# A change to a kernel

A Trainium2 kernel in raw Bass. Each change is traced through the code before it is run; then its result is given, and at the end why.

## The inputs

From the reference program:

~~~python
kernel_name = 'mk_flamingo_gated_d1_seqx_r4_b91f9f'
~~~

The reference program's inputs, by name, type and shape:

~~~text
x: float32 [4, 512, 512]
ctx_2048: float32 [4, 512, 512]
mask_Bx1xS2_ff0: float32 [4, 1, 512]
g_xattn: float32 [1]
g_ffn: float32 [1]
L0_ffn_U: float32 [8, 512, 64]
L0_ffn_V: float32 [8, 64, 512]
L0_ffn_W1: float32 [512, 512]
L0_ffn_b1: float32 [512]
L0_ffn_W2: float32 [512, 8]
L0_ffn_b2: float32 [8]
~~~

## The kernel

This version passes the check below. Lines that stand in the diff are not repeated here, as marked.

~~~python
from contextlib import ExitStack
import concourse.bass as bass
# ... lines 3 to 13 stand in the diff
AMAX_LEAST = 1e-12
# ... lines 15 to 21 stand in the diff
def gated_block(nc, x_in, ctx_in, mask_in, g_xattn, g_ffn, U_in, V_in, W1_in, b1_in, W2_in, b2_in, out):
    B, S, D = x_in.shape
    K, _, R = U_in.shape
    KR = K * R
    T = S // P
    C = D // P
    E = KR // P
    assert T == C == E == 4 and D == KR == 512 and ctx_in.shape[1] == D
    W = T * D
    HW = W // 2
    with ExitStack() as stack:
        def sb(name, shape, dt=F32):
            return stack.enter_context(nc.sbuf_tensor(name, shape, dt))
        def sem(name):
            return stack.enter_context(nc.semaphore(name))
        x = sb("x", [P, B * T, D])
        xn = sb("xn", [P, B, W])
        cx = sb("cx", [P, B, W])
# ... lines 40 to 59 stand in the diff
        b2 = sb("b2", [P, K])
        gates = sb("gates", [P, 2])
# ... lines 62 to 67 stand in the diff
        ve = sb("ve", [P, B + 1, T])
        root = sb("root", [P, B + 1, T])
# ... lines 70 to 85 stand in the diff
        top = sb("top", [P, T])
        low = sb("low", [P, T, K])
        ex = sb("ex", [P, T, K])
        tot = sb("tot", [P, T])
        rtot = sb("rtot", [P, T])
        alpha = sb("alpha", [P, T, K])
# ... lines 92 to 98 stand in the diff
            return turn[(T + t) % 3][:, :].rearrange("p (c s) -> p c s", s=P)
        def turn_y(t):
            return turn[(2 * T + t) % 3][:, :].rearrange("p (c s) -> p c s", s=P)
        x_loaded = [sem(f"x_loaded{b}") for b in range(B)]
# ... lines 103 to 117 stand in the diff
        root_ready = sem("root_ready")
# ... lines 119 to 129 stand in the diff
        xqT_ready = sem("xqT_ready")
        attn_ready = sem("attn_ready")
        x1_ready = sem("x1_ready")
        y_ready = sem("y_ready")
        y_turned = sem("y_turned")
        y_hi_ready = sem("y_hi_ready")
        y_lo_ready = sem("y_lo_ready")
        h_ready = sem("h_ready")
        relu_ready = sem("relu_ready")
        logits_ready = sem("logits_ready")
        low_ready = sem("low_ready")
        ex_ready = sem("ex_ready")
        vy_ready = sem("vy_ready")
        z_ready = sem("z_ready")
        z_turned = sem("z_turned")
        z_hi_ready = sem("z_hi_ready")
        z_lo_ready = sem("z_lo_ready")
        o_ready = sem("o_ready")
        result_ready = sem("result_ready")
        dve_done = sem("dve_done")
        block = stack.enter_context(nc.Block())
        @block.sync
        def _(sp):
            def load_x(b):
                sp.dma_start(x[:, b * T:(b + 1) * T, :],
                             x_in[b].rearrange("(t p) d -> p t d", p=P)).then_inc(x_loaded[b], 16)
# ... lines 156 to 173 stand in the diff
                    sp.dma_start(out[b, t * P:(t + 1) * P, :], x[:, b * T + t, :]).then_inc(out_stored, 16)
            sp.wait_ge(out_stored, 16 * B * T)
        @block.gpsimd
# ... lines 177 to 182 stand in the diff
                nc.gpsimd.affine_select(out=m[:, :], in_=m[:, :], compare_op=ALU.not_equal, fill=1.0, base=0,
                                        pattern=[[-1, P]], channel_multiplier=1).then_inc(consts_ready, 1)
            pool.wait_ge(consts_ready, 2)
            def inverse_root(n, slot):
# ... lines 187 to 216 stand in the diff
                inverse_root(B + b, B)
        @block.scalar
        def _(act):
            act.dma_start(gates[:, 0:1], g_xattn.unsqueeze(0).to_broadcast([P, 1])).then_inc(small_loaded, 16)
            act.dma_start(gates[:, 1:2], g_ffn.unsqueeze(0).to_broadcast([P, 1])).then_inc(small_loaded, 16)
            act.dma_start(b2[:, :], b2_in.unsqueeze(0).to_broadcast([P, K])).then_inc(small_loaded, 16)
# ... lines 223 to 231 stand in the diff
                for t in range(T):
# ... lines 233 to 263 stand in the diff
                act.wait_ge(ln_ready, B + b + 1)
                for t in range(T):
                    nc.scalar.activation(y[:, t, :], x[:, b * T + t, :], ACT.Identity,
                                         bias=nmr[:, B, t:t + 1], scale=rstd[:, B, t:t + 1]).then_inc(y_ready, 1)
            def hi_y(b):
                for t in range(T):
# ... lines 270 to 277 stand in the diff
            def exp_low(b):
                act.wait_ge(low_ready, b + 1)
                nc.scalar.activation(ex[:, :, :], low[:, :, :], ACT.Exp).then_inc(ex_ready, 1)
            def hi_z(b):
                for t in range(T):
# ... lines 283 to 307 stand in the diff
            done = [0]
            def link(ins):
                done[0] += 1
# ... lines 311 to 320 stand in the diff
                moments_end(slot)
            def moments_end(slot):
                for t in range(T):
                    join(T - 1)
                    link(v.bn_aggr(mv[:, slot, t, :], bn[:, t, :]))
                join()
                v.tensor_scalar(ve[:, slot, :], mv[:, slot, :, 1], LN_EPS, None, ALU.add).then_inc(var_ready, 1)
            def norms(n, slot):
                dve.wait_ge(root_ready, n + 1)
                dve.wait_ge(var_ready, n + 1)
                link(v.tensor_tensor(newt[:, :], root[:, slot, :], root[:, slot, :], ALU.mult))
                join()
                link(v.tensor_tensor(newt[:, :], newt[:, :], ve[:, slot, :], ALU.mult))
                join()
                link(v.tensor_scalar(newt[:, :], newt[:, :], -0.5, 1.5, ALU.mult, ALU.add))
                join()
                link(v.tensor_tensor(rstd[:, slot, :], root[:, slot, :], newt[:, :], ALU.mult))
                join()
                v.scalar_tensor_tensor(nmr[:, slot, :], mv[:, slot, :, 0], -1.0, rstd[:, slot, :],
                                       ALU.mult, ALU.mult).then_inc(ln_ready, 1)
            def x_max(b):
                dve.wait_ge(xn_ready, b + 1)
                link(v.tensor_reduce(amax[:, 0, b:b + 1], xn[:, b, :], AX.X, ALU.max, apply_absolute_value=True))
# ... lines 344 to 366 stand in the diff
                     .then_inc(ready, 1)
            xq2 = xq[:, :, :].rearrange("p t d -> p (t d)")
# ... lines 369 to 382 stand in the diff
                dve.wait_ge(x1_ready, T * b + t + 1)
                link(v.bn_stats(bn[:, t, :], xt))
            def lo_y(b, t):
                dve.wait_ge(y_hi_ready, T * b + t + 1)
                here = slice(t * P, (t + 1) * P)
                v.tensor_tensor(yT_lo[:, :, here], turn_y(t), yT_hi[:, :, here], ALU.subtract)\
                 .then_inc(y_lo_ready, 1)
            def softmax_down(b):
                dve.wait_ge(logits_ready, b + 1)
                lg = logits[:, 0:T * K].rearrange("p (t k) -> p t k", k=K)
                link(v.tensor_tensor(logit[:, :, :], lg, b2[:, :].unsqueeze(1).to_broadcast([P, T, K]), ALU.add))
                join()
                link(v.tensor_reduce(top[:, :], logit[:, :, :], AX.X, ALU.max))
                join()
                v.tensor_tensor(low[:, :, :], logit[:, :, :], top[:, :].unsqueeze(2).to_broadcast([P, T, K]),
                                ALU.subtract).then_inc(low_ready, 1)
            def softmax_up(b):
                dve.wait_ge(ex_ready, b + 1)
                link(v.tensor_reduce(tot[:, :], ex[:, :, :], AX.X, ALU.add))
                join()
                link(v.reciprocal(rtot[:, :], tot[:, :]))
                join()
                link(v.tensor_tensor(alpha[:, :, :], ex[:, :, :], rtot[:, :].unsqueeze(2).to_broadcast([P, T, K]),
                                     ALU.mult))
                join()
            def weigh(b, t):
                dve.wait_ge(vy_ready, T * b + t + 1)
                if t == 0:
                    dve.wait_ge(z_turned, T * b)
                v.scalar_tensor_tensor(z[:, t, :].rearrange("p (k r) -> p k r", r=R),
                                       prod[t][:, :].rearrange("p (k r) -> p k r", r=R), Z_DOWN,
                                       alpha[:, t, :].unsqueeze(2).to_broadcast([P, K, R]),
                                       ALU.mult, ALU.mult).then_inc(z_ready, 1)
            def lo_z(b, t):
                dve.wait_ge(z_hi_ready, T * b + t + 1)
                here = slice(t * P, (t + 1) * P)
                v.tensor_tensor(zT_lo[:, :, here], turn_z(t), zT_hi[:, :, here], ALU.subtract)\
                 .then_inc(z_lo_ready, 1)
            def add_ffn(b, t):
                dve.wait_ge(o_ready, T * b + t + 1)
# ... lines 423 to 442 stand in the diff
            link(v.reciprocal(wup[:, :], wpow[:, :]))
# ... lines 444 to 484 stand in the diff
                    quantise_x(b + 1)
                softmax_down(b)
                if ahead:
                    quantise_ctx(b + 1, (0,))
                softmax_up(b)
# ... lines 490 to 515 stand in the diff
            mm, transpose = nc.tensor.matmul, nc.tensor.transpose
            def turn_tile(dst, src, eye):
# ... lines 518 to 543 stand in the diff
                    elif b:
                        pe.wait_ge(y_lo_ready, T * (b - 1) + t + 2)
                    turn_tile(turn_x(t), xq[:, t, :], ident16[:, :]).then_inc(xq_turned, 1)
            def attend(b, t):
                if t == 0:
                    pe.wait_ge(cq_ready, 2 * b + 2)
                if b:
                    pe.wait_ge(z_ready, T * (b - 1) + t + 1)
                pe.wait_ge(xqT_ready, T * b + t + 1)
                for c in range(C):
                    last = mm(prod[t][:, :], xqT[:, c, t * P:(t + 1) * P], cq[:, c, :],
                              start=(c == 0), stop=(c == C - 1))
                last.then_inc(attn_ready, 1)
            def turn_y1(b, t):
                pe.wait_ge(y_ready, T * b + t + 1)
                if t == 3:
                    pe.wait_ge(y_lo_ready, T * b + 1)
                elif b:
                    pe.wait_ge(z_lo_ready, T * (b - 1) + t + 2)
                turn_tile(turn_y(t), y[:, t, :], ident[:, :]).then_inc(y_turned, 1)
            def hidden(b):
                pe.wait_ge(y_lo_ready, T * b + T)
                for e in range(C):
                    if b:
                        pe.wait_ge(result_ready, T * (b - 1) + e + 1)
# ... lines 569 to 588 stand in the diff
                    pe.wait_ge(z_lo_ready, T * b + 1)
                elif ahead:
                    pe.wait_ge(xqT_ready, T * (b + 1) + t + 2)
                turn_tile(turn_z(t), z[:, t, :], ident[:, :]).then_inc(z_turned, 1)
            def o_products(b, t, ahead):
                pe.wait_ge(z_lo_ready, T * b + t + 1)
                if ahead:
                    pe.wait_ge(x1_ready, T * (b + 1) + t + 1)
# ... lines 597 to 634 stand in the diff
_INS = ["x", "ctx_2048", "mask_Bx1xS2_ff0", "g_xattn", "g_ffn", "L0_ffn_U", "L0_ffn_V", "L0_ffn_W1", "L0_ffn_b1",
        "L0_ffn_W2", "L0_ffn_b2"]
def kernel(**inputs):
    import numpy as np
    import concourse.bacc as bacc
    from concourse.bass_utils import run_bass_kernel_spmd
    nc = bacc.Bacc("TRN2", target_bir_lowering=False, num_devices=1)
    arrays, args = {}, []
    for name in _INS:
        a = np.ascontiguousarray(inputs[name])
        arrays[f"in_{name}"] = a
        args.append(nc.dram_tensor(f"in_{name}", a.shape, mybir.dt.from_np(a.dtype), kind="ExternalInput").ap())
    out = nc.dram_tensor("out", arrays["in_x"].shape, F32, kind="ExternalOutput").ap()
    gated_block(nc, *args, out)
    result = run_bass_kernel_spmd(nc, [arrays], core_ids=[0])
    return result.results[0]["out"]
~~~

## The check

Each version is built for the chip and then run in the instruction-level simulator with its race detector on. The run must end, and the outputs must be finite and agree with the reference within bounds. A version can fail by a data race, a semaphore race, a deadlock, NaN or inf, wrong values, a read of memory that it has not written, or a refusal by the build. The simulator fills memory that was never written with NaN and refuses most reads of bytes that still belong to an earlier tile. The race detector takes semaphore waits and drains, with what follows from them, as order. Queue order serves between TensorE's matmuls and transposes, except in the row-tile case below; on another engine it does not order a compute instruction's write after an earlier compute instruction's read, whatever the distance. It also counts as data races, when nothing orders them, two engines on one PSUM bank and 32-partition quadrant, reads included; two matmuls from different row tiles of one tiling mode into one bank and quadrant; and two Pool instructions in which different Q7 cores both read or both write the same 16 partitions, the cores being counted from each operand's start partition. A wait on an engine's compute instruction covers its earlier compute instructions. Most reads of SBUF or PSUM bytes last written under another tensor's name are refused, padding included.

## Change 1, to the kernel above

~~~diff
--- before.py
+++ after.py
@@ -3,11 +3,12 @@
 from concourse import mybir
 F32 = mybir.dt.float32
 F16 = mybir.dt.float16
+BF16 = mybir.dt.bfloat16
+U16 = mybir.dt.uint16
 U32 = mybir.dt.uint32
 ALU = mybir.AluOpType
 ACT = mybir.ActivationFunctionType
 AX = mybir.AxisListType
-ABSMAX = bass.bass_isa.ReduceOp.absmax
 P = 128
 FP8_MAX = 448.0
 FP8_LEAST = 2.0 ** -6
@@ -15,7 +16,8 @@
 LN_EPS = 1e-5
 KEEP4 = 2.0 ** 20
 EXPONENT = 0x7F800000
-HALF = 0x00400000
+EXPONENT16 = 0x7F80
+HALF16 = 0x0040
 WEIGHT_TOP = 2.0 ** 14
 WEIGHT_LEAST = 2.0 ** -100
 Z_DOWN = 2.0 ** -9
@@ -40,20 +42,22 @@
         xq = sb("xq", [P, T, D], F16)
         cq = sb("cq", [P, C, D], F16)
         xqT = sb("xqT", [P, C, S], F16)
-        magic = sb("magic", [P, 2, HW])
+        magic = sb("magic", [P, 2, W], BF16)
         shifted = sb("shifted", [P, 2, HW])
         y = sb("y", [P, T, D])
         yT_hi = sb("yT_hi", [P, C, S], F16)
         yT_lo = sb("yT_lo", [P, C, S], F16)
         hT = sb("hT", [P, C, S])
         z = sb("z", [P, T, KR])
-        zT_hi = sb("zT_hi", [P, E, S], F16)
-        zT_lo = sb("zT_lo", [P, E, S], F16)
+        zT = sb("zT", [P, 2, E, S], F16)
+        zT_hi, zT_lo = zT[:, 0], zT[:, 1]
         W1_hi, W1_lo = sb("W1_hi", [P, C, D], F16), sb("W1_lo", [P, C, D], F16)
         VT_hi, VT_lo = sb("VT_hi", [P, C, KR], F16), sb("VT_lo", [P, C, KR], F16)
         UT_hi, UT_lo = sb("UT_hi", [P, E, D], F16), sb("UT_lo", [P, E, D], F16)
-        W1_raw, V_raw, U_raw = hT, z, y
-        U_raw4 = U_raw[:, :, :].rearrange("p c (k r) -> p c k r", r=R)
+        W1_raw, V_raw, VT32 = hT[:, :, :], z[:, :, :], z[:, :, :]
+        U_raw = zT[:, :, :, :].rearrange("p a e s -> p (a e s)").bitcast(F32).rearrange("p (c q) -> p c q", q=KR)
+        U_raw4 = U_raw.rearrange("p c (k r) -> p c k r", r=R)
+        UT32 = xn[:, 0, :].rearrange("p (e d) -> p e d", d=D)
         tmask = sb("tmask", [P, B, D])
         W2 = sb("W2", [P, C, K])
         b1 = sb("b1", [P, C])
@@ -62,6 +66,7 @@
         tgates = sb("tgates", [P, 2])
         ident = sb("ident", [P, P])
         ident16 = sb("ident16", [P, P], F16)
+        ones = sb("ones", [3, P])
         minus_half = sb("minus_half", [P, T])
         bn = sb("bn", [P, T, 6])
         mv = sb("mv", [P, B + 1, T, 2])
@@ -70,16 +75,20 @@
         newt = sb("newt", [P, T])
         rstd = sb("rstd", [P, B + 1, T])
         nmr = sb("nmr", [P, B + 1, T])
-        wmax = sb("wmax", [P, 3])
-        wall = sb("wall", [P, 3])
+        wsum = sb("wsum", [P, 3])
+        wtop = sb("wtop", [3, 1])
+        wdiag = sb("wdiag", [3, 3])
         wpow = sb("wpow", [P, 3])
         wup = sb("wup", [P, 3])
         wdown = sb("wdown", [P, 3])
         amax = sb("amax", [P, 2, B])
         amax2 = sb("amax2", [P, 2])
+        atop = sb("atop", [2, 1])
+        adiag = sb("adiag", [2, 2])
         aall = sb("aall", [P, 2])
         qrec = sb("qrec", [P, 2])
         qscale = sb("qscale", [P, 2])
+        qscale20 = sb("qscale20", [P, 2])
         undo_a = sb("undo_a", [P, 1])
         undo_o = sb("undo_o", [P, 1])
         logit = sb("logit", [P, T, K])
@@ -92,7 +101,7 @@
         prod = [stack.enter_context(nc.psum_tensor(f"prod{t}", [P, 512], F32)) for t in range(4)]
         turn = [stack.enter_context(nc.psum_tensor(f"turn{n}", [P, 512], F32)) for n in range(3)]
         logits = stack.enter_context(nc.psum_tensor("logits", [P, 512], F32))
-        banks8 = [*prod, *turn, logits]
+        top_turned, top_all = logits[:, 0:P], logits[:, P:2 * P]
         def turn_x(t):
             return turn[t % 3][:, :].bitcast(F16)[:, 0:D].rearrange("p (c s) -> p c s", s=P)
         def turn_z(t):
@@ -103,15 +112,20 @@
         ctx_loaded = [sem(f"ctx_loaded{b}") for b in range(B)]
         w_loaded = [sem(f"w_loaded{n}") for n in range(3)]
         small_loaded = sem("small_loaded")
+        mask_loaded = sem("mask_loaded")
         out_stored = sem("out_stored")
         consts_ready = sem("consts_ready")
         ones_laid = sem("ones_laid")
         gates_ready = sem("gates_ready")
-        wmax_ready = sem("wmax_ready")
+        w_summed = sem("w_summed")
+        wtop_turned = sem("wtop_turned")
+        wdiag_ready = sem("wdiag_ready")
         wall_ready = sem("wall_ready")
         wscale_ready = sem("wscale_ready")
-        w_turned = sem("w_turned")
-        w_scaled = sem("w_scaled")
+        v_turned = sem("v_turned")
+        v_out = sem("v_out")
+        u_turned = sem("u_turned")
+        u_out = sem("u_out")
         w_hi_ready = sem("w_hi_ready")
         w_lo_ready = sem("w_lo_ready")
         var_ready = sem("var_ready")
@@ -119,11 +133,14 @@
         ln_ready = sem("ln_ready")
         xn_ready = sem("xn_ready")
         amax_ready = sem("amax_ready")
+        atop_turned = sem("atop_turned")
+        adiag_ready = sem("adiag_ready")
         aall_ready = sem("aall_ready")
         mask_added = sem("mask_added")
         tmask_ready = sem("tmask_ready")
         qscale_ready = sem("qscale_ready")
-        scaled_ready = sem("scaled_ready")
+        x_scaled = sem("x_scaled")
+        ctx_scaled = sem("ctx_scaled")
         xq_ready = sem("xq_ready")
         cq_ready = sem("cq_ready")
         xq_turned = sem("xq_turned")
@@ -156,18 +173,17 @@
             def load_ctx(b):
                 sp.dma_start(cx[:, b, :].rearrange("p (c n) -> p c n", n=D),
                              ctx_in[b].rearrange("(c p) n -> p c n", p=P)).then_inc(ctx_loaded[b], 16)
-            sp.dma_start(W1_raw[:, :, :], W1_in.rearrange("(c p) e -> p c e", p=P)).then_inc(w_loaded[0], 16)
-            load_x(0)
-            sp.dma_start(V_raw[:, :, :], V_in.rearrange("k r d -> (k r) d").rearrange("(e p) d -> p e d", p=P))\
+            for b in range(B):
+                load_x(b)
+                load_ctx(b)
+            sp.dma_start(W1_raw, W1_in.rearrange("(c p) e -> p c e", p=P)).then_inc(w_loaded[0], 16)
+            sp.dma_start(V_raw, V_in.rearrange("k r d -> (k r) d").rearrange("(e p) d -> p e d", p=P))\
               .then_inc(w_loaded[1], 16)
-            load_x(1)
+            sp.dma_start(tmask[:, :, :].rearrange("p b d -> p (b d)"),
+                         mask_in.rearrange("b o d -> o (b d)").to_broadcast([P, B * D])).then_inc(mask_loaded, 16)
             for c in range(C):
                 sp.dma_start(U_raw4[:, c], U_in[:, c * P:(c + 1) * P, :].rearrange("k p r -> p k r"))\
                   .then_inc(w_loaded[2], 16)
-            for b in range(2, B):
-                load_x(b)
-            for b in range(B):
-                load_ctx(b)
             for b in range(B):
                 for t in range(T):
                     sp.wait_ge(result_ready, T * b + t + 1)
@@ -177,6 +193,7 @@
         def _(pool):
             for m in (ident, ident16):
                 nc.gpsimd.memset(m[:, :], 0.0).then_inc(ones_laid, 1)
+            nc.gpsimd.memset(ones[:, :], 1.0)
             nc.gpsimd.memset(minus_half[:, :], -0.5)
             pool.wait_ge(ones_laid, 2)
             for m in (ident, ident16):
@@ -187,30 +204,19 @@
                 pool.wait_ge(var_ready, n + 1)
                 nc.gpsimd.tensor_tensor(root[:, slot, :], ve[:, slot, :], minus_half[:, :], ALU.pow)\
                   .then_inc(root_ready, 1)
-            def lo_part(n, lo, scaled, hi):
-                pool.wait_ge(w_hi_ready, n + 1)
-                nc.gpsimd.tensor_tensor(lo, scaled, hi, ALU.subtract).then_inc(w_lo_ready, 1)
             def add_mask(b):
                 pool.wait_ge(xn_ready, b + 1)
-                xb = x[:, b * T:(b + 1) * T, :]
-                nc.gpsimd.tensor_tensor(xb, xb, tmask[:, b:b + 1, :].to_broadcast([P, T, D]), ALU.add)\
-                  .then_inc(mask_added, 1)
-            inverse_root(0, 0)
-            inverse_root(1, 1)
-            pool.wait_ge(wmax_ready, 3)
-            nc.gpsimd.partition_all_reduce(wall[:, :], wmax[:, :], P, ABSMAX).then_inc(wall_ready, 1)
-            inverse_root(2, 2)
+                for t in range(T):
+                    xt = x[:, b * T + t, :]
+                    nc.gpsimd.tensor_tensor(xt, xt, tmask[:, b, :], ALU.add).then_inc(mask_added, 1)
+            for b in range(B):
+                inverse_root(b, b)
             pool.wait_ge(gates_ready, 1)
+            pool.wait_ge(mask_loaded, 16)
             nc.gpsimd.tensor_scalar(tmask[:, :, :], tmask[:, :, :], tgates[:, 0:1], 1.0, ALU.mult, ALU.mult)\
               .then_inc(tmask_ready, 1)
-            inverse_root(3, 3)
-            lo_part(0, W1_lo[:, :, :], W1_raw[:, :, :], W1_hi[:, :, :])
             pool.wait_ge(tmask_ready, 1)
             add_mask(0)
-            pool.wait_ge(amax_ready, 1)
-            nc.gpsimd.partition_all_reduce(aall[:, :], amax2[:, :], P, ABSMAX).then_inc(aall_ready, 1)
-            lo_part(1, VT_lo[:, :, :], V_raw[:, :, :], VT_hi[:, :, :])
-            lo_part(2, UT_lo[:, :, :], U_raw[:, :, :], UT_hi[:, :, :])
             inverse_root(B, B)
             for b in range(1, B):
                 add_mask(b)
@@ -223,9 +229,7 @@
             act.dma_start(b1[:, :], b1_in.rearrange("(c p) -> p c", p=P),
                           allow_slow_non_contiguous=True).then_inc(small_loaded, 16)
             act.dma_start(W2[:, :, :], W2_in.rearrange("(c p) k -> p c k", p=P)).then_inc(small_loaded, 16)
-            act.dma_start(tmask[:, :, :].rearrange("p b d -> p (b d)"),
-                          mask_in.rearrange("b o d -> o (b d)").to_broadcast([P, B * D])).then_inc(small_loaded, 16)
-            act.wait_ge(small_loaded, 6 * 16)
+            act.wait_ge(small_loaded, 5 * 16)
             nc.scalar.activation(tgates[:, :], gates[:, :], ACT.Tanh).then_inc(gates_ready, 1)
             def norm_x(b):
                 act.wait_ge(ln_ready, b + 1)
@@ -233,31 +237,22 @@
                     last = nc.scalar.activation(xn[:, b, t * D:(t + 1) * D], x[:, b * T + t, :], ACT.Identity,
                                                 bias=nmr[:, b, t:t + 1], scale=rstd[:, b, t:t + 1])
                 last.then_inc(xn_ready, 1)
-            def parts_of_turned(n, raw, hi):
-                act.wait_ge(w_turned, 4 * n)
-                for c in range(4):
-                    bank = banks8[4 * (n - 1) + c]
-                    nc.scalar.activation(raw[:, c, :], bank[:, :], ACT.Copy, scale=wup[:, n:n + 1])
-                    last = nc.scalar.activation(hi[:, c, :], bank[:, :], ACT.Copy, scale=wup[:, n:n + 1])
-                last.then_inc(w_hi_ready, 1)
-            norm_x(0)
-            norm_x(1)
-            act.wait_ge(wscale_ready, 1)
-            nc.scalar.activation(W1_raw[:, :, :], W1_raw[:, :, :], ACT.Copy, scale=wup[:, 0:1]).then_inc(w_scaled, 1)
-            act.wait_ge(w_scaled, 1)
-            nc.scalar.activation(W1_hi[:, :, :], W1_raw[:, :, :], ACT.Copy).then_inc(w_hi_ready, 1)
-            norm_x(2)
-            parts_of_turned(1, V_raw, VT_hi)
-            norm_x(3)
-            parts_of_turned(2, U_raw, UT_hi)
-            def scale_halves(b):
-                for which, src in ((0, xn), (1, cx)):
-                    for h in range(2):
-                        half = src[:, b, h * HW:(h + 1) * HW]
-                        nc.scalar.activation(half, half, ACT.Copy, scale=qscale[:, which:which + 1])\
-                          .then_inc(scaled_ready, 1)
-            def turn_out_x(b):
-                for t in range(T):
+            def sum_abs(n, raw, junk):
+                nc.scalar.activation(junk.bitcast(BF16), raw, ACT.Abs, accum_out=wsum[:, n:n + 1])\
+                  .then_inc(w_summed, 1)
+            def hi_part(n, hi, raw):
+                act.wait_ge(w_summed, n + 1)
+                nc.scalar.activation(hi[:, :, :], raw, ACT.Copy, scale=wup[:, n:n + 1]).then_inc(w_hi_ready, 1)
+            def scale_half(b, which, h):
+                if b:
+                    act.wait_ge((xq_ready, cq_ready)[which], 2 * b)
+                src = (xn, cx)[which][:, b, h * HW:(h + 1) * HW]
+                nc.scalar.activation(magic[:, which, h * HW:(h + 1) * HW], src, ACT.Copy,
+                                     scale=qscale20[:, which:which + 1])
+                nc.scalar.activation(src, src, ACT.Copy, scale=qscale[:, which:which + 1])\
+                  .then_inc((x_scaled, ctx_scaled)[which], 1)
+            def turn_out_x(b, tiles=range(T)):
+                for t in tiles:
                     act.wait_ge(xq_turned, T * b + t + 1)
                     nc.scalar.activation(xqT[:, :, t * P:(t + 1) * P], turn_x(t), ACT.Copy).then_inc(xqT_ready, 1)
             def norm_x1(b):
@@ -270,8 +265,8 @@
                     act.wait_ge(y_turned, T * b + t + 1)
                     nc.scalar.activation(yT_hi[:, :, t * P:(t + 1) * P], turn_y(t), ACT.Copy)\
                       .then_inc(y_hi_ready, 1)
-            def relu_h(b):
-                for c in range(C):
+            def relu_h(b, chunks):
+                for c in chunks:
                     act.wait_ge(h_ready, C * b + c + 1)
                     nc.scalar.activation(hT[:, c, :], prod[c][:, :], ACT.Relu,
                                          bias=b1[:, c:c + 1], scale=wdown[:, 0:1]).then_inc(relu_ready, 1)
@@ -283,25 +278,56 @@
                     act.wait_ge(z_turned, T * b + t + 1)
                     nc.scalar.activation(zT_hi[:, :, t * P:(t + 1) * P], turn_z(t), ACT.Copy)\
                       .then_inc(z_hi_ready, 1)
-            act.wait_ge(qscale_ready, 1)
-            scale_halves(0)
-            turn_out_x(0)
-            scale_halves(1)
-            act.wait_ge(w_lo_ready, 3)
+            for b in range(B):
+                norm_x(b)
+            act.wait_ge(w_loaded[0], 16)
+            sum_abs(0, W1_raw, W1_hi[:, :, :])
+            for c in range(C):
+                act.wait_ge(v_turned, C)
+                last = nc.scalar.activation(VT32[:, c, :], prod[c][:, :], ACT.Copy)
+            last.then_inc(v_out, 1)
+            act.wait_ge(qscale_ready, 2)
+            for which in (1, 0):
+                for h in range(2):
+                    scale_half(0, which, h)
+            act.wait_ge(v_out, 1)
+            sum_abs(1, VT32, VT_hi[:, :, :])
+            turn_out_x(0, (0, 1))
+            act.wait_ge(w_loaded[2], 16 * C)
+            sum_abs(2, U_raw, UT_hi[:, :, :])
+            turn_out_x(0, (2, 3))
+            act.wait_ge(wscale_ready, 1)
+            hi_part(0, W1_hi, W1_raw)
+            act.wait_ge(xq_ready, 2)
+            for e in range(E):
+                act.wait_ge(u_turned, e + 1)
+                nc.scalar.activation(UT32[:, e, :], prod[e][:, :], ACT.Copy).then_inc(u_out, 1)
             norm_x1(0)
             hi_y(0)
+            hi_part(1, VT_hi, VT32)
+            act.wait_ge(u_out, E)
+            hi_part(2, UT_hi, UT32)
+            act.wait_ge(w_lo_ready, 1)
             for b in range(B):
                 ahead = b + 1 < B
-                relu_h(b)
+                if ahead:
+                    scale_half(b + 1, 0, 0)
+                    scale_half(b + 1, 0, 1)
+                relu_h(b, (0, 1))
+                if ahead:
+                    scale_half(b + 1, 1, 0)
+                relu_h(b, (2, 3))
                 if ahead:
                     turn_out_x(b + 1)
                 exp_low(b)
+                if ahead:
+                    scale_half(b + 1, 1, 1)
+                if b == 0:
+                    act.wait_ge(w_lo_ready, 3)
                 hi_z(b)
                 if ahead:
                     norm_x1(b + 1)
                     hi_y(b + 1)
-                if b + 2 < B:
-                    scale_halves(b + 2)
         @block.vector
         def _(dve):
             v = nc.vector
@@ -311,10 +337,15 @@
                 ins.then_inc(dve_done, 1)
             def join(but=0):
                 dve.wait_ge(dve_done, done[0] - but)
-            def weight_max(n, raw):
-                dve.wait_ge(w_loaded[n], 16 * (1 if n < 2 else C))
-                v.tensor_reduce(wmax[:, n:n + 1], raw[:, :, :], AX.XY, ALU.max, apply_absolute_value=True)\
-                 .then_inc(wmax_ready, 1)
+            def lo_part(n, lo, raw, hi):
+                dve.wait_ge(w_hi_ready, n + 1)
+                v.scalar_tensor_tensor(lo[:, :, :], raw, wup[:, n:n + 1], hi[:, :, :], ALU.mult, ALU.subtract)\
+                 .then_inc(w_lo_ready, 1)
+            def over_partitions(n, top, diag, turned, ready):
+                dve.wait_ge(turned, 1)
+                link(v.tensor_reduce(top[:, :], top_turned[0:n, :], AX.X, ALU.max))
+                join()
+                v.tensor_scalar(diag[:, :], ident[0:n, 0:n], top[:, :], None, ALU.mult).then_inc(ready, 1)
             def moments(b, slot):
                 for t in range(T):
                     link(v.bn_stats(bn[:, t, :], x[:, b * T + t, :]))
@@ -344,23 +375,23 @@
             def ctx_max(b):
                 dve.wait_ge(ctx_loaded[b], 16)
                 link(v.tensor_reduce(amax[:, 1, b:b + 1], cx[:, b, :], AX.X, ALU.max, apply_absolute_value=True))
-            def quantise(dst, src, count, halves, ready):
+            def quantise(dst, src, which, halves, scaled, count, ready):
                 k = len(halves)
                 part = [slice(h * HW, (h + 1) * HW) for h in halves]
-                m = [magic[:, h, :] for h in halves]
+                m = [magic[:, which, p] for p in part]
                 for i in range(k):
-                    dve.wait_ge(scaled_ready, count + halves[i] + 1)
-                    link(v.tensor_scalar(m[i].bitcast(U32), src[:, part[i]].bitcast(U32), EXPONENT, HALF,
+                    dve.wait_ge(scaled, count + halves[i] + 1)
+                    link(v.tensor_scalar(m[i].bitcast(U16), m[i].bitcast(U16), EXPONENT16, HALF16,
                                          ALU.bitwise_and, ALU.bitwise_or))
+                least = 1.5 * FP8_LEAST * KEEP4
                 for i in range(k):
                     join(k - 1)
-                    link(v.tensor_scalar(m[i], m[i], 1.5 * FP8_LEAST, KEEP4, ALU.max, ALU.mult))
+                    link(v.scalar_tensor_tensor(shifted[:, halves[i], :], m[i], least, src[:, part[i]],
+                                                ALU.max, ALU.add))
                 for i in range(k):
                     join(k - 1)
-                    link(v.tensor_tensor(shifted[:, halves[i], :], src[:, part[i]], m[i], ALU.add))
-                for i in range(k):
-                    join(k - 1)
-                    link(v.tensor_tensor(dst[:, part[i]], shifted[:, halves[i], :], m[i], ALU.subtract))
+                    link(v.scalar_tensor_tensor(dst[:, part[i]], m[i], least, shifted[:, halves[i], :],
+                                                ALU.max, ALU.subtract))
                 for i in range(k):
                     join(k - 1 - i)
                     v.tensor_scalar(dst[:, part[i]], dst[:, part[i]], FP8_MAX, -FP8_MAX, ALU.min, ALU.max)\
@@ -369,14 +400,13 @@
             cq2 = cq[:, :, :].rearrange("p c n -> p (c n)")
             def quantise_x(b, halves=(0, 1)):
                 dve.wait_ge(xq_turned, T * b)
-                quantise(xq2, xn[:, b, :], 4 * b, halves, xq_ready)
+                quantise(xq2, xn[:, b, :], 0, halves, x_scaled, 2 * b, xq_ready)
             def quantise_ctx(b, halves=(0, 1)):
                 dve.wait_ge(attn_ready, T * b)
-                quantise(cq2, cx[:, b, :], 4 * b + 2, halves, cq_ready)
+                quantise(cq2, cx[:, b, :], 1, halves, ctx_scaled, 2 * b, cq_ready)
             def add_attn(b, t):
                 dve.wait_ge(attn_ready, T * b + t + 1)
-                if t == 0:
-                    dve.wait_ge(mask_added, b + 1)
+                dve.wait_ge(mask_added, T * b + t + 1)
                 xt = x[:, b * T + t, :]
                 v.scalar_tensor_tensor(xt, prod[t][:, :], undo_a[:, :], xt, ALU.mult, ALU.add)\
                  .then_inc(x1_ready, 1)
@@ -423,20 +453,42 @@
                 xt = x[:, b * T + t, :]
                 v.scalar_tensor_tensor(xt, prod[t][:, :], undo_o[:, :], xt, ALU.mult, ALU.add)\
                  .then_inc(result_ready, 1)
-            weight_max(0, W1_raw)
             dve.wait_ge(x_loaded[0], 16)
             moments(0, 0)
-            weight_max(1, V_raw)
-            dve.wait_ge(x_loaded[1], 16)
-            moments(1, 1)
+            ctx_max(0)
             norms(0, 0)
-            weight_max(2, U_raw)
-            norms(1, 1)
-            dve.wait_ge(x_loaded[2], 16)
-            moments(2, 2)
-            x_max(0)
+            for b in range(1, B):
+                dve.wait_ge(x_loaded[b], 16)
+                moments(b, b)
+                ctx_max(b)
+                norms(b, b)
+                x_max(b - 1)
+            x_max(B - 1)
+            join()
+            v.tensor_reduce(amax2[:, :], amax[:, :, :], AX.X, ALU.max).then_inc(amax_ready, 1)
+            dve.wait_ge(consts_ready, 2)
+            over_partitions(2, atop, adiag, atop_turned, adiag_ready)
+            dve.wait_ge(aall_ready, 1)
+            link(v.tensor_scalar(aall[:, :], top_all[:, 0:2], AMAX_LEAST, None, ALU.max))
+            join()
+            link(v.reciprocal(qrec[:, :], aall[:, :]))
+            join()
+            v.tensor_scalar(qscale20[:, :], qrec[:, :], -FP8_MAX, KEEP4, ALU.mult, ALU.mult).then_inc(qscale_ready, 1)
+            v.tensor_scalar(qscale[:, :], qrec[:, :], -FP8_MAX, None, ALU.mult).then_inc(qscale_ready, 1)
+            link(v.tensor_scalar(aall[:, :], aall[:, :], 1.0 / FP8_MAX, None, ALU.mult))
+            dve.wait_ge(gates_ready, 1)
+            join()
+            link(v.tensor_tensor(undo_a[:, :], aall[:, 0:1], aall[:, 1:2], ALU.mult))
+            join()
+            link(v.tensor_tensor(undo_a[:, :], undo_a[:, :], tgates[:, 0:1], ALU.mult))
+            quantise_ctx(0)
+            quantise_x(0, (0,))
+            quantise_x(0, (1,))
+            add_attn(0, 0)
+            over_partitions(3, wtop, wdiag, wtop_turned, wdiag_ready)
+            add_attn(0, 1)
             dve.wait_ge(wall_ready, 1)
-            link(v.tensor_scalar(wpow[:, :], wall[:, :], WEIGHT_LEAST, None, ALU.max))
+            link(v.tensor_scalar(wpow[:, :], top_all[:, 0:3], WEIGHT_LEAST, None, ALU.max))
             join()
             link(v.tensor_scalar(wpow[:, :].bitcast(U32), wpow[:, :].bitcast(U32), EXPONENT, None, ALU.bitwise_and))
             join()
@@ -444,41 +496,19 @@
             link(v.tensor_scalar(wdown[:, :], wpow[:, :], 1.0 / WEIGHT_TOP, None, ALU.mult))
             join()
             v.tensor_scalar(wup[:, :], wup[:, :], WEIGHT_TOP, None, ALU.mult).then_inc(wscale_ready, 1)
-            norms(2, 2)
-            dve.wait_ge(x_loaded[3], 16)
-            moments(3, 3)
-            x_max(1)
-            norms(3, 3)
-            x_max(2)
-            ctx_max(0)
-            x_max(3)
-            for b in range(1, B):
-                ctx_max(b)
-            join()
-            v.tensor_reduce(amax2[:, :], amax[:, :, :], AX.X, ALU.max).then_inc(amax_ready, 1)
-            dve.wait_ge(aall_ready, 1)
-            link(v.tensor_scalar(aall[:, :], aall[:, :], AMAX_LEAST, None, ALU.max))
-            join()
-            link(v.reciprocal(qrec[:, :], aall[:, :]))
-            join()
-            v.tensor_scalar(qscale[:, :], qrec[:, :], FP8_MAX, None, ALU.mult).then_inc(qscale_ready, 1)
-            quantise_x(0)
-            quantise_ctx(0)
-            dve.wait_ge(gates_ready, 1)
-            link(v.tensor_scalar(aall[:, :], aall[:, :], 1.0 / FP8_MAX, None, ALU.mult))
-            join()
-            link(v.tensor_tensor(undo_a[:, :], aall[:, 0:1], aall[:, 1:2], ALU.mult))
+            add_attn(0, 2)
+            add_attn(0, 3)
+            moments_end(B)
             link(v.scalar_tensor_tensor(undo_o[:, :], wdown[:, 1:2], 1.0 / Z_DOWN, wdown[:, 2:3], ALU.mult, ALU.mult))
             join()
-            link(v.tensor_tensor(undo_a[:, :], undo_a[:, :], tgates[:, 0:1], ALU.mult))
             link(v.tensor_tensor(undo_o[:, :], undo_o[:, :], tgates[:, 1:2], ALU.mult))
-            join()
-            for t in range(T):
-                add_attn(0, t)
-            moments_end(B)
+            dve.wait_ge(wscale_ready, 1)
+            lo_part(0, W1_lo, W1_raw, W1_hi)
             norms(B, B)
             for t in range(T):
                 lo_y(0, t)
+            lo_part(1, VT_lo, VT32, VT_hi)
+            lo_part(2, UT_lo, UT32, UT_hi)
             for b in range(B):
                 ahead = b + 1 < B
                 if ahead:
@@ -490,26 +520,28 @@
                 weigh(b, 0)
                 if ahead:
                     quantise_ctx(b + 1, (1,))
-                for t in range(1, T):
-                    weigh(b, t)
-                    lo_z(b, t - 1)
+                weigh(b, 1)
+                lo_z(b, 0)
+                weigh(b, 2)
+                lo_z(b, 1)
                 if ahead:
                     add_attn(b + 1, 0)
-                lo_z(b, T - 1)
-                if ahead:
-                    for t in range(1, T):
-                        add_attn(b + 1, t)
+                weigh(b, 3)
+                lo_z(b, 2)
+                if ahead:
+                    add_attn(b + 1, 1)
+                    add_attn(b + 1, 2)
+                lo_z(b, 3)
+                if ahead:
+                    add_attn(b + 1, 3)
                     moments_end(B)
                     norms(B + b + 1, B)
                 add_ffn(b, 0)
                 add_ffn(b, 1)
-                if ahead:
-                    lo_y(b + 1, 0)
-                    lo_y(b + 1, 1)
                 add_ffn(b, 2)
                 if ahead:
-                    lo_y(b + 1, 2)
-                    lo_y(b + 1, 3)
+                    for t in range(T):
+                        lo_y(b + 1, t)
                 add_ffn(b, 3)
         @block.tensor
         def _(pe):
@@ -518,26 +550,31 @@
                 for c in range(4):
                     last = transpose(dst[:, c, :], src[:, c * P:(c + 1) * P], eye)
                 return last
-            def three_pass(dst, a_hi, a_lo, m_hi, m_lo):
+            def three_pass(dst, a_hi, a_lo, m_hi, m_lo, between=()):
+                between = iter(between)
                 for c in range(4):
                     mm(dst, a_hi(c), m_hi(c), start=(c == 0), stop=False)
+                    next(between, None)
                     mm(dst, a_hi(c), m_lo(c), start=False, stop=False)
-                for c in range(4):
+                    next(between, None)
+                    next(between, None)
                     last = mm(dst, a_lo(c), m_hi(c), start=False, stop=(c == 3))
+                    next(between, None)
                 return last
+            def spread(src, n, top, diag, turned, wanted, ready):
+                transpose(top_turned[0:n, :], src, ident[:, :]).then_inc(turned, 1)
+                pe.wait_ge(wanted, 1)
+                mm(top_all[:, 0:n], ones[0:n, :], diag[:, :], start=True, stop=True).then_inc(ready, 1)
             pe.wait_ge(consts_ready, 2)
             pe.wait_ge(w_loaded[1], 16)
             for c in range(C):
                 for e in range(E):
-                    last = transpose(banks8[c][:, e * P:(e + 1) * P], V_raw[:, e, c * P:(c + 1) * P], ident[:, :])
-                last.then_inc(w_turned, 1)
-            pe.wait_ge(w_loaded[2], 16 * C)
-            for e in range(E):
-                for c in range(C):
-                    last = transpose(banks8[4 + e][:, c * P:(c + 1) * P], U_raw[:, c, e * P:(e + 1) * P], ident[:, :])
-                last.then_inc(w_turned, 1)
-            def turn_xq(b):
-                for t in range(T):
+                    last = transpose(prod[c][:, e * P:(e + 1) * P], V_raw[:, e, c * P:(c + 1) * P], ident[:, :])
+                last.then_inc(v_turned, 1)
+            pe.wait_ge(amax_ready, 1)
+            spread(amax2[:, :], 2, atop, adiag, atop_turned, adiag_ready, aall_ready)
+            def turn_xq(b, tiles=range(T)):
+                for t in tiles:
                     pe.wait_ge(xq_ready, 2 * b + t // 2 + 1)
                     if t == 3:
                         pe.wait_ge(xqT_ready, T * b + 1)
@@ -569,20 +606,18 @@
                     cols = slice(e * P, (e + 1) * P)
                     three_pass(prod[e][:, :], lambda c: W1_hi[:, c, cols], lambda c: W1_lo[:, c, cols],
                                lambda c: yT_hi[:, c, :], lambda c: yT_lo[:, c, :]).then_inc(h_ready, 1)
+            def v_products(b, t, between=()):
+                rows = slice(t * P, (t + 1) * P)
+                three_pass(prod[t][:, :], lambda c: yT_hi[:, c, rows], lambda c: yT_lo[:, c, rows],
+                           lambda c: VT_hi[:, c, :], lambda c: VT_lo[:, c, :], between).then_inc(vy_ready, 1)
             def logit_products(b):
-                if b:
-                    pe.wait_ge(low_ready, b)
                 for t in range(T):
                     for c in range(C):
-                        if t == 0:
-                            pe.wait_ge(relu_ready, C * b + c + 1)
                         last = mm(logits[:, t * K:(t + 1) * K], hT[:, c, t * P:(t + 1) * P], W2[:, c, :],
                                   start=(c == 0), stop=(c == C - 1))
-                last.then_inc(logits_ready, 1)
-            def v_products(b, t):
-                rows = slice(t * P, (t + 1) * P)
-                three_pass(prod[t][:, :], lambda c: yT_hi[:, c, rows], lambda c: yT_lo[:, c, rows],
-                           lambda c: VT_hi[:, c, :], lambda c: VT_lo[:, c, :]).then_inc(vy_ready, 1)
+                        if (t, c) == (T - 1, C - 1):
+                            last.then_inc(logits_ready, 1)
+                        yield
             def turn_z1(b, t, ahead):
                 pe.wait_ge(z_ready, T * b + t + 1)
                 if t == 3:
@@ -597,38 +632,58 @@
                 rows = slice(t * P, (t + 1) * P)
                 three_pass(prod[t][:, :], lambda c: zT_hi[:, c, rows], lambda c: zT_lo[:, c, rows],
                            lambda c: UT_hi[:, c, :], lambda c: UT_lo[:, c, :]).then_inc(o_ready, 1)
-            pe.wait_ge(w_hi_ready, 3)
-            turn_xq(0)
-            for t in range(T):
-                attend(0, t)
+            pe.wait_ge(v_out, 1)
+            turn_xq(0, (0, 1))
+            attend(0, 0)
+            attend(0, 1)
+            pe.wait_ge(w_summed, 3)
+            pe.wait_ge(aall_ready, 1)
+            pe.wait_ge(qscale_ready, 1)
+            spread(wsum[:, :], 3, wtop, wdiag, wtop_turned, wdiag_ready, wall_ready)
+            turn_xq(0, (2, 3))
+            attend(0, 2)
+            attend(0, 3)
+            for e in range(E):
+                pe.wait_ge(x1_ready, e + 1)
+                for c in range(C):
+                    last = transpose(prod[e][:, c * P:(c + 1) * P], U_raw[:, c, e * P:(e + 1) * P], ident[:, :])
+                last.then_inc(u_turned, 1)
             for t in range(T):
                 turn_y1(0, t)
-            pe.wait_ge(w_lo_ready, 3)
+            pe.wait_ge(w_lo_ready, 1)
+            pe.wait_ge(u_out, E)
             hidden(0)
             for b in range(B):
                 ahead = b + 1 < B
                 if ahead:
                     turn_xq(b + 1)
-                logit_products(b)
-                v_products(b, 0)
-                for t in range(1, T):
-                    v_products(b, t)
-                    turn_z1(b, t - 1, ahead)
+                if b:
+                    pe.wait_ge(low_ready, b)
+                else:
+                    pe.wait_ge(w_lo_ready, 2)
+                pe.wait_ge(relu_ready, C * (b + 1))
+                v_products(b, 0, logit_products(b))
+                v_products(b, 1)
+                turn_z1(b, 0, ahead)
+                v_products(b, 2)
+                turn_z1(b, 1, ahead)
                 if ahead:
                     attend(b + 1, 0)
-                turn_z1(b, T - 1, ahead)
-                if ahead:
-                    for t in range(1, T):
-                        attend(b + 1, t)
-                o_products(b, 0, ahead)
-                o_products(b, 1, ahead)
-                if ahead:
-                    turn_y1(b + 1, 0)
-                    turn_y1(b + 1, 1)
-                o_products(b, 2, ahead)
-                if ahead:
-                    turn_y1(b + 1, 2)
-                    turn_y1(b + 1, 3)
+                v_products(b, 3)
+                turn_z1(b, 2, ahead)
+                if ahead:
+                    attend(b + 1, 1)
+                    attend(b + 1, 2)
+                turn_z1(b, 3, ahead)
+                if ahead:
+                    attend(b + 1, 3)
+                if not b:
+                    pe.wait_ge(w_lo_ready, 3)
+                for t in range(3):
+                    o_products(b, t, ahead)
+                if ahead:
+                    for t in range(T):
+                        turn_y1(b + 1, t)
                 o_products(b, 3, ahead)
                 if ahead:
                     hidden(b + 1)
~~~

### Trace

1. Hunks in order.
- Constants: BF16/U16, EXPONENT16, HALF16; ABSMAX dropped.
- Buffers: `magic` becomes bf16 [P,2,W]; `zT` joins hi and lo; `U_raw` is a view of `zT`, `UT32` of `xn[:,0]`, `VT32` of `z`. New `ones`, `wsum`, `wtop`, `wdiag`, `atop`, `adiag`, `qscale20`.
- PSUM: `top_turned` and `top_all` are columns of the `logits` bank.
- Semaphores: `scaled_ready` splits into `x_scaled` and `ctx_scaled`; `w_turned` into `v_turned` and `u_turned`; adds `v_out`, `u_out`, `mask_loaded`, `w_summed`, `atop_turned`, `adiag_ready`, `wtop_turned`, `wdiag_ready`.
- SP: x and ctx load first, then weights and mask.
- Pool: all-reduces and lo parts removed; mask added per tile.
- ACT: `sum_abs`, `hi_part`, `scale_half`, new order.
- DVE: `lo_part`, `over_partitions`, a shorter `quantise`, new order.
- PE: `spread`, interleaved logits, new order.

2. Are the new quantise values right? `qscale` = -448/amax and `qscale20` is that times 2^20. `magic` holds bf16 of x*qscale20. AND with 0x7F80 drops sign and mantissa, and OR with 0x0040 gives 1.5*2^(e+20). Then `shifted` = m + src and dst = m - shifted = -src rounded, with src already negated, so the sign comes back. The fp32 ulp at 1.5*2^(e+20) is 2^(e-3), which is the three-bit grid. A bf16 round-up to the next binade happens only for values that the grid rounds to that power of two anyway. The arithmetic stands.

3. Does the sum in place of the max break the weight scale? It only gives a smaller power of two: `wup` and `wdown` both come from `wpow`, and hi plus lo in fp16 keep enough bits. No value fault appears there.

4. Partition spread. PE transposes `amax2` [P,2] into `top_turned[0:2]`; DVE waits `turned` 1, reduces, joins, writes `adiag`, and increments `adiag_ready`. PE does `pe.wait_ge(wanted, 1)` before a K=2 product with `ones`. DVE is out of the bank when PE writes `top_all`. `ones` is set on Pool before the affine selects, so `consts_ready` 2 covers it. The second spread follows `pe.wait_ge(qscale_ready, 1)`, which comes after DVE's read of `top_all[:, 0:2]`. DVE reads `top_all[:, 0:3]` after `wall_ready`; the logits products start behind `w_lo_ready` 2, which is later in DVE's chain. No bank conflict.

5. Bank traffic of `prod`. V transposes fill prod0 to 3; ACT waits `v_turned` 4 and copies out, `v_out` 1; PE waits `v_out` before `attend(0, 0)`. The U transposes into prod[e] wait `x1_ready` e+1, so DVE's read is finished. `hidden(0)` is behind `pe.wait_ge(u_out, E)`. All are ordered.

6. Shared bytes. `UT32` overwrites `xn[:,0]` after `act.wait_ge(xq_ready, 2)`, when DVE has finished both halves of batch 0. `U_raw` stays under the name `zT`, so no name change occurs; `hi_z(0)` follows `w_lo_ready` 3. `junk` in `W1_hi` is overwritten by `hi_part` only after `act.wait_ge(w_summed, n + 1)`. `VT32` is read by `sum_abs(1)` after `v_out`. These self-waits on ACT are present.

7. `scale_half` holds two adjacent ACT instructions. The first reads `src` and writes `magic`; the second is `nc.scalar.activation(src, src, ACT.Copy, scale=qscale[...])`, which writes `src`. First trip, b=0, which=1, h=0: instruction 1 reads cx[:,0,0:1024], instruction 2 writes the same bytes. Is there a wait between them? The only wait in the function, `if b: act.wait_ge((xq_ready, cq_ready)[which], 2 * b)`, stands before instruction 1, and is skipped for b=0. Instruction 1 carries no `then_inc`, so nothing could wait on it alone.

8. Could something else order that pair? The outer `act.wait_ge(qscale_ready, 2)` precedes both. The increment of `ctx_scaled` sits on instruction 2 and orders DVE, not the pair. Under the check, queue order on an engine other than TensorE does not order a write after an earlier read. Trip b=0, which=0 does the same on xn[:,0], and b=1 on xn[:,1] after `xq_ready` 2; the last, b=3, likewise. So a read and a write of the same 1024 columns remain unordered in every call. The removed `scale_halves` had only the in-place instruction, so the read by a second instruction is new.

9. Does the rest of DVE keep such pairs apart? In `quantise`, `m` is last read by the linked subtract, and `join(k - 1 - i)` covers it before the next call rewrites `m` or `shifted`. `magic` is rewritten by ACT for b after `xq_ready` 2b in its x half and after `cq_ready` 2b in its ctx half. `aall` is rewritten in place after the joined reciprocal. These close.

10. Deadlock trace. DVE: `quantise_ctx(0)` needs `ctx_scaled` 2, `quantise_x` needs `x_scaled` 1 and 2, and ACT issues all four before `sum_abs(1)`. PE turns tiles 0 and 1, attends, then waits `w_summed` 3; ACT reaches `sum_abs(2)` after `xq_turned` 2. DVE's `over_partitions(3, ...)` gets `wtop_turned`, then `wall_ready`. Tiles 2 and 3 follow with `xqT_ready` 1 already met. `hi_part(0)`, the U copies, `norm_x1(0)` and `lo_part(0)` then run in a chain without a cycle. Each batch loop's `scale_half(b+1, ...)` precedes the wait in DVE that needs it. No hang shows.

11. Weighing: values, names, banks and waits close elsewhere. The pair in `scale_half` is certain on every schedule as an unordered write after read, and is met first at the ctx half of batch 0. The forecast is a data race reported on `cx`.

Verdict before the run: it fails with a data race (chance of passing: 13 in 100).

### Result

The version passed the check.

## Why change 1 passed

A near version deadlocked:

~~~text
DeadlockException: Deadlock detected!
simulate(): machine quiescent with 37 timeline(s) still parked — deadlock:
  core 0 I-1071: parked on SemWait { wait: SyncWait { sync_type: semaphore, id: 132, ant_name: Some("amax_ready"), wait_mode: sem_ge_imm, wait_value: Some(1), wait_reg: None }, receive_overhead_ns: 29 }
  core 0 I-119: parked on SemWait { wait: SyncWait { sync_type: semaphore, id: 128, ant_name: Some("var_ready"), wait_mode: sem_ge_imm, wait_value: Some(3), wait_reg: None }, receive_overhead_ns: 35 }
[cut]
~~~

From that version to this one:

~~~diff
--- before.py
+++ after.py
@@ -279,4 +279,6 @@
                     nc.scalar.activation(zT_hi[:, :, t * P:(t + 1) * P], turn_z(t), ACT.Copy)\
                       .then_inc(z_hi_ready, 1)
+            for b in range(B):
+                norm_x(b)
             act.wait_ge(w_loaded[0], 16)
             sum_abs(0, W1_raw, W1_hi[:, :, :])
@@ -285,5 +287,5 @@
                 last = nc.scalar.activation(VT32[:, c, :], prod[c][:, :], ACT.Copy)
             last.then_inc(v_out, 1)
-            act.wait_ge(qscale_ready, 1)
+            act.wait_ge(qscale_ready, 2)
             for which in (1, 0):
                 for h in range(2):
~~~

The start-up chain could break most easily. The loop calling `norm_x(b)` keeps it whole: its `last.then_inc(xn_ready, 1)` is the only increment of `xn_ready`.

The near version lacks that loop. `dve.wait_ge(xn_ready, b + 1)` in `x_max(0)` then never passes. That call follows `norms(1, 1)`, so DVE has raised `var_ready` to 2, and Pool parks in `inverse_root(2, 2)` on `var_ready` 3, as I-119 shows. `amax_ready` is never raised, so PE parks ahead of the first `spread`, as I-1071 shows. The deciding rule, that a wait needs an increment, comes from code and message.

The near version also has `act.wait_ge(qscale_ready, 1)`. DVE raises the semaphore after `qscale20` and again after `qscale`, so only 2 covers both operands. That weaker wait's effect is not run: the deadlock came first.

The pair in `scale_half` was not reported, although the check's wording denies queue order to a write after an earlier read. Likely the in-place instruction's own read of the same columns stands between; no run shows this. The Trainium skill (PSUM page) calls ScalarE's queue strict FIFO, which orders starts; the pass settles nothing about the chip.

The trace in hindsight. Steps 8 and 11 went wrong; what step 7 reads from the code is true. Step 11 treated the first read in `scale_half` and the write of `nc.scalar.activation(src, src, ACT.Copy, scale=qscale[:, which:which + 1])` as a certain report, from the check's sentence alone. It did not ask whether the in-place instruction counts differently, since it reads the same 1024 columns before writing them. The printed code shows that in-place read; the stated rule, taken literally, supported the forecast, and the run disagrees with that reading.

Step 10 began its DVE trace at `quantise_ctx(0)`. It never visited `norms(b, b)`, `x_max(b - 1)` and ACT's `norm_x(b)`, where the near version hung. Following `xn_ready` to its sole increment would have closed that place. Step 10 also never counted `act.wait_ge(qscale_ready, 2)` against its two increments. Its finding of no hang was right. The remaining closures in steps 2 to 6 and 9 hold on recount.

To carry over. When a change reorders an engine's start-up, find for every wait the call that raises its semaphore, and match the waited count to the last operand needed. Do not call an unwaited same-engine read followed by an in-place rewrite of the same bytes a certain report on ScalarE.
